# Gated cross-attention block followed by top-k routed expert feed-forward layer

A Trainium2 kernel in raw Bass, and a series of changes to it. Each change is traced through the code, then its result is given.

The kernel normalises `x` in four chunks of four 128-row tiles, attends over 1601 context rows, adds the gated result and normalises again, then routes 512 rows to each of eight experts and puts their outputs back. Attention runs as 16 units of 13 key tiles: PE multiplies, DVE reduces each row's maximum over 16 tiles per unit, ACT moves PSUM results to SBUF, and Pool makes most of the first and second norms and most of the three-part splits of the projections. PSUM has eight banks: 0 to 2 rotate for ACT, 3 to 6 for DVE, and bank 7 (`PV`) holds the value transposes of group 0 and the attention sums. Every order between engines is a counted semaphore: `s_mv1` counts chunks of first-norm statistics, `s_rows` split blocks, `s_mm` and `s_mr` maximum tiles. After the units come the threshold search, the ranking and the expert loop with its gathers and scatters.

## The inputs

The reference program's inputs, by name, type and shape:

~~~text
x: float32 [1, 2048, 256]
ctx_1024: float32 [1, 1601, 256]
g_xattn: float32 [1]
g_ffn: float32 [1]
L0_xattn_Wq: float32 [256, 32]
L0_xattn_bq: float32 [32]
L0_xattn_Wk: float32 [256, 32]
L0_xattn_bk: float32 [32]
L0_xattn_Wv: float32 [256, 32]
L0_xattn_bv: float32 [32]
L0_xattn_Wo: float32 [32, 256]
L0_xattn_bo: float32 [256]
L0_ffn_router_w: float32 [256, 8]
L0_ffn_router_b: float32 [8]
L0_ffn_w1: float32 [8, 256, 1024]
L0_ffn_b1: float32 [8, 1024]
L0_ffn_w2: float32 [8, 1024, 256]
L0_ffn_b2: float32 [8, 256]
~~~

## The kernel

This version passes the check below. Parts that the changes do not touch are left out, as marked.

~~~python
from contextlib import ExitStack
import numpy as np
import concourse.bass as bass
from concourse import mybir
F32 = mybir.dt.float32
F32R = mybir.dt.float32r
BF16 = mybir.dt.bfloat16
U16 = mybir.dt.uint16
I32 = mybir.dt.int32
U32 = mybir.dt.uint32
ALU = mybir.AluOpType
ACT = mybir.ActivationFunctionType
AX = mybir.AxisListType
P = 128
S = 2048
D = 256
KEYS = 1601
NH = 8
HD = 4
E = 8
TOPK = 512
FF = 1024
EPS = 1e-5
SCALE = 1.0 / np.sqrt(np.float32(D / NH))
QT = S // P
NC = 4
CT = QT // NC
CW = CT * P
NKT = -(-KEYS // P)
FULLKT = KEYS // P
KREST = KEYS - FULLKT * P
HG = 4
NG = NH // HG
KB = [(0, 512), (512, 512), (1024, 512), (1536, KREST)]
NKB = len(KB) * NG
MAXW = 401
MAXSTEP = 400
QUARTERS = 4
UQ = 2
UW = UQ * P
PARTS = CT // UQ
PER_CHUNK = NG * PARTS
UNITS = NC * PER_CHUNK
TILES = UQ * 2 * QUARTERS
LEAD = 4
PROBS = 6
ROW_V = 28
KROW_M = 24
HALF_BITS = 15
DIGIT = 3
WAYS = 1 << DIGIT
STEPS = HALF_BITS // DIGIT
SPLIT_T = 8
BIG = 4096.0
KD = D // P
NF = FF // P
UP_BANKS = (3, 4, 7)
NT = TOPK // P
PAIRS = NF // 2
LAG = 2
STEPS_F = NF - LAG
DOWN = STEPS_F + NT
C_ID, C_LOW, C_GRP = 0, 128, 256
C_MASK = 384
C_HEAD = 389
C_PT = 391
C_ONE = C_PT + 2 * QT
C_ALL = C_ONE + 128
C_IOTA = C_ALL
C_END = C_IOTA + P
# ... lines 71 to 92 left out
def build(nc, x, ctxt, g_x, g_f, Wq, bq, Wk, bk, Wv, bv, Wo, bo, rw, rb, w1, b1, w2, b2, cf, cdigits, out, x2d):
# ... lines 94 to 101 left out
    with es:
        def sb(name, shape, dt=F32):
            return es.enter_context(nc.sbuf_tensor(name, shape, dt))
        def sem(name):
            return es.enter_context(nc.semaphore(name))
# ... lines 107 to 126 left out
        def ar(name, shape, dt=F32):
            return arena.enter_context(nc.sbuf_tensor(name, shape, dt))
# ... lines 129 to 167 left out
        with nc.sbuf_tensor("ctx_sb", [P, NKT, D], F32) as ctx_sb, nc.sbuf_tensor("ctxT", [P, KD, KEYS], F32) as ctxT:
# ... lines 169 to 203 left out
        runs = sb("runs", [P, 2, E, QT])
        offs = sb("offs", [P, 2, E])
        posr = sb("posr", [P, 2, E * QT])
        res = sb("res", [P, E, QT])
        dat = sb("dat", [P, E, QT, 5], BF16)
        gsum = sb("gsum", [P, NT])
        gall = sb("gall", [P, E, NT])
        idx_new = sb("idx_new", [P, NT], U32)
        idx_get = sb("idx_get", [P, NT], U32)
        idx_mid = sb("idx_mid", [P, NT], U32)
        idx_put = sb("idx_put", [P, NT], U32)
        ps = es.enter_context(nc.psum_tensor("ps", [P, 8, 512], F32))
        PV, JOB = 7, 2
        CTX_BANKS = (0, 1, 3, 6)
        job = ps[:, JOB, :]
        s_cst, s_wts, s_gate, s_rwts, s_b1, s_b2 = [sem(n) for n in ("consts_in", "weights_in", "gates_in", "router_in", "b1_in", "b2_in")]
        s_x = [sem(f"x_in{c}") for c in range(NC)]
        s_ctx = [sem(f"ctx_in{c}") for c in range(4)]
        s_zero, s_wrep, s_tg, s_bob, s_bf = [sem(n) for n in ("zeroed", "weights_spread", "tanh_done", "bo_scaled", "consts_cast")]
        s_biasp, s_bias = sem("bias_psum"), sem("bias_ready")
        s_ct, s_ctt, s_ctt1 = sem("ctx_transposed"), sem("ctx_taken_low_half"), sem("ctx_taken_high_half")
        s_kp = sem("k_projected")
        s_v, s_vp = sem("v_transposed"), sem("v_ready")
        s_st1, s_mv1, s_ve1, s_rs1, s_xn = [sem(n) for n in ("ln1_stats", "ln1_mean_var", "ln1_var_eps", "ln1_rstd", "ln1_out")]
        s_st2, s_mv2, s_ve2, s_rs2, s_x2 = [sem(n) for n in ("ln2_stats", "ln2_mean_var", "ln2_var_eps", "ln2_rstd", "ln2_out")]
        s_xb = sem("x_plus_bo")
# ... lines 230 to 257 left out
        def kt_rows(kt):
            return P if kt < FULLKT else KREST
        def at_least(eng, s, n):
            if isinstance(n, int) and n <= 0:
                return
            eng.wait_ge(s, n)
        def apart(eng, s, n):
            at_least(eng, s, n)
            if not isinstance(n, int):
                eng.nop(nofuse=True)
        def unit(u):
            c, r = divmod(u, PER_CHUNK)
            return c, r // PARTS, r % PARTS, r
        def tiles_by(u, i):
            if u == 0:
                return TILES + (tiles_by(1, -1) - TILES) * (i + 1) // (2 * NKT)
            return min(TILES * UNITS, TILES * (u + 1) + TILES * (i + 1 + 2 * LEAD) // (2 * NKT))
        def act_bank(n):
            return n % 3
        def dve_bank(n):
            return 3 + 2 * (n % 2)
        def band(p):
            return slice(64 * p, 64 * p + 64)
        PLACE = 10
        O_THIS, O_LAST, BACK_AT, WO_AT = (2, 4), (0, 4), (0, 7), ((0, 10), (0, 12))
        XN_AT, Q_AT = ((0, 9), (0, 11)), ((1, 3), (1, 6))
        X2_AT, ROUTER_AT = ((2, 6), (2, 8)), ((2, 10), (2, 12))
        LAST = NC - 1
        HALF_O, HALF_BACK, HALF_WO, HALF_B1, HALF_X2, HALF_ROUTER = [(UNITS - 1, k) for k in (2, 3, 5, 8, 10, 12)]
        def part_of(c, half):
            return c if c < LAST else LAST + half
        def o_part(c, g, half):
            return NG * c + g + (half if (c, g) == (LAST, 1) else 0)
        def part_tiles(c, half):
            return range(CT) if c < LAST else range(UQ * half, UQ * half + UQ)
        LN1_AT, LN2_AT = ((0, 0), (0, 1), (0, 2), (0, 3)), ((1, 2), (1, 3), (1, 4), (1, 5))
        FIRST_VALUES, FIRST_KEYS, FIRST_QUERIES = (2, 6, 10, 13), (3, 7), 11
        BLOCKS = [("k", j, 0) for j in range(4)] + [("q", 0, 0)] + [("k", j, 1) for j in range(4)] + [("q", 0, 1)]
        def rows_of(c, g):
            return BLOCKS.index(("q", 0, g)) + 1 if c == 0 else NKB + NG * c + g + 1
        def split_rest(eng, op, n, half, w):
            apart(eng, s_rows, n)
            apart(eng, s_c1, n + 1)
            apart(eng, s_xf, n + 1)
            op.tensor_tensor(t1[:, 0:w], xf[:, half, 0:w], c1[:, 0:w], ALU.add).then_inc(s_t1, 1)
        def split_rows(eng, op, n, w, dst):
            apart(eng, s_c2, n + 1)
            op.tensor_tensor(dst, t1[:, 0:w], c2[:, 0:w], ALU.add).then_inc(s_rows, 1)
        @block.sync
        def _(sp):
# ... lines 308 to 317 left out
            sp.dma_start(ctx_sb[0:KREST, FULLKT, :], ctxt[0, FULLKT * P:KEYS, :]).then_inc(s_ctx[3], 16)
            for c in range(1, NC):
                sp.dma_start(xs[:, CT * c:CT * c + CT, :], x_v[:, CT * c:CT * c + CT, :]).then_inc(s_x[c], 16)
            for j, g in enumerate((g_x, g_f)):
# ... lines 322 to 329 left out
            def load_w1(e, half):
                a = FF // 2 * half
                sp.dma_start(w1raw[:, :, a:a + FF // 2], w1_v[:, e, :, a:a + FF // 2]).then_inc(s_w1in[half], 16)
            def load_w2(e, half):
                a = NF // 2 * half
                sp.dma_start(w2raw[:, a:a + NF // 2, :], w2_v[:, e, a:a + NF // 2, :]).then_inc(s_w2in[half], 16)
# ... lines 336 to 349 left out
            for e in range(1, E):
# ... lines 351 to 355 left out
                for half in range(2):
# ... lines 357 to 359 left out
                    load_w2(e, half)
            sp.wait_ge(s_out1, 16 * (NC + 1))
            sp.wait_ge(s_x2st, 16 * (NC + 2))
            sp.wait_ge(s_put, 16 * NT * E)
        @block.gpsimd
        def _(pool):
# ... lines 366 to 373 left out
            def rstd(c, mv, rs, s_mv, s_ve, s_rs):
                pool.wait_ge(s_mv, c + 1)
                nc.gpsimd.tensor_scalar(rs, mv, EPS, None, ALU.add).then_inc(s_ve, 1)
                pool.wait_ge(s_ve, c + 1)
                nc.gpsimd.tensor_tensor(rs, rs, mhalfp[:, 0:rs.shape[1]], ALU.pow).then_inc(s_rs, 1)
            def rstd_1(c):
                rstd(c, mv1[:, CT * c:CT * c + CT, 1], rstd1[:, CT * c:CT * c + CT], s_mv1, s_ve1, s_rs1)
            def rstd_2(c, half=0):
                ts = part_tiles(c, half)
                rstd(part_of(c, half), mv2[:, ts[0]:ts[-1] + 1, 1], rstd2[:, ts[0]:ts[-1] + 1], s_mv2, s_ve2, s_rs2)
            def add_rb(c):
                pool.wait_ge(s_rwts, 64)
                pool.wait_ge(s_lgr, 2 * (c + 1))
                rows = lg[:, CT * c:CT * c + CT, :]
                nc.gpsimd.tensor_tensor(rows, rows, rbb[:, :].unsqueeze(1).to_broadcast([P, CT, E]), ALU.add).then_inc(s_lg, 1)
            def add_bo(c):
                apart(pool, s_xn, c + 1)
                nc.gpsimd.tensor_tensor(xs[:, bass.ts(c, CT), :], xs[:, bass.ts(c, CT), :],
                                        bob[:, :].unsqueeze(1).to_broadcast([P, CT, D]), ALU.add).then_inc(s_xb, 1)
            def add_wo(c):
                pool.wait_ge(s_xb, c + 1)
                pool.wait_ge(s_wt, 2 * (c + 1))
                rows = xs[:, CT * c:CT * c + CT, :]
                nc.gpsimd.tensor_tensor(rows, rows, x2[:, :, :], ALU.add).then_inc(s_x1, 1)
            rstd_1(0)
            for b, (lo, w) in enumerate(KB):
                split_rest(pool, nc.gpsimd, 5 + b, (5 + b) % 2, w)
                pool.wait_ge(s_kpad0, 4)
                at_least(pool, s_kpad1, b - 1)
                split_rows(pool, nc.gpsimd, 5 + b, w, krows[:, b % 2, 0:w])
            split_rest(pool, nc.gpsimd, 9, 1, CW)
            split_rows(pool, nc.gpsimd, 9, CW, qrows[:, 1, 0:CW])
            rstd_1(1)
            rstd_1(2)
            pool.wait_ge(s_bob, 1)
            add_bo(0)
            def ln1_apply(c):
                at_least(pool, s_T, KD * c)
                pool.wait_ge(s_rs1, c + 1)
                for t in range(CT):
                    n = CT * c + t
                    last = nc.gpsimd.tensor_scalar(xn[:, t, :], xs[:, n, :], mv1[:, n, 0:1], rstd1[:, n:n + 1],
                                                   ALU.subtract, ALU.mult)
                last.then_inc(s_xn, 1)
            def ln2_apply(c):
                at_least(pool, s_X, KD * c)
# ... lines 420 to 429 left out
                    nc.gpsimd.tensor_copy(w1h[:, :, a:a + 2 * P], w1raw[:, :, a:a + 2 * P]).then_inc(s_w1h, 1)
                    pool.wait_ge(s_w2in[pair // 2], 16)
                    nc.gpsimd.tensor_copy(w2h[:, f:f + 2, :], w2raw[:, f:f + 2, :]).then_inc(s_w2h, 1)
                    pool.wait_ge(s_w1h, pair + 1)
                    nc.gpsimd.tensor_tensor(w1l[:, :, a:a + 2 * P], w1raw[:, :, a:a + 2 * P],
                                            w1h[:, :, a:a + 2 * P].bitcast(F32), ALU.subtract).then_inc(s_w1l, 1)
                    pool.wait_ge(s_w2h, pair + 1)
                    nc.gpsimd.tensor_tensor(w2l[:, f:f + 2, :], w2raw[:, f:f + 2, :],
                                            w2h[:, f:f + 2, :].bitcast(F32), ALU.subtract).then_inc(s_w2l, 1)
            for c in range(NC):
                n = NKB + NG * (c + 1)
                if c + 1 < NC:
                    if c + 1 == NC - 1:
                        rstd_1(c + 1)
                    ln1_apply(c + 1)
                    add_bo(c + 1)
                if c > 0:
                    add_wo(c - 1)
                if c + 1 < NC:
                    for g in range(NG):
                        split_rest(pool, nc.gpsimd, n + g, g, CW)
                        split_rows(pool, nc.gpsimd, n + g, CW, qrows[:, g, CW * (c + 1):CW * (c + 2)])
                if c > 0:
                    rstd_2(c - 1)
                    ln2_apply(c - 1)
# ... lines 455 to 470 left out
            def keep_put(e):
                at_least(pool, s_put, 16 * NT * e)
                apart(pool, s_im, e + 1)
                nc.gpsimd.tensor_copy(idx_put[:, :], idx_mid[:, :]).then_inc(s_ip, 1)
                apart(pool, s_ip, e + 1)
            def keep_mid(e):
                for t in range(NT):
                    pool.wait_ge(s_gat[t], 16 * (e + 1))
                nc.gpsimd.tensor_copy(idx_mid[:, :], idx_get[:, :]).then_inc(s_im, 1)
                apart(pool, s_im, e + 1)
# ... lines 481 to 493 left out
            nc.gpsimd.tensor_tensor(dat[:, :, :, 4], res[:, :, :], dat[:, :, :, 3], ALU.subtract).then_inc(s_dat, 1)
            pool.wait_ge(s_x2st, 16 * (NC + 2))
            gather(0)
            keep_mid(0)
            gather(1)
            pool.wait_ge(s_out1, 16 * (NC + 1))
            for e in range(E):
                keep_put(e)
# ... lines 502 to 507 left out
        def _(act):
            def take(dst, src, s):
                return nc.scalar.activation(dst, src, ACT.Copy).then_inc(s, 1)
            def qk_bias(n, half, kind, g, w, bank, s_ready, cnt_ready):
# ... lines 512 to 520 left out
                nc.scalar.activation(xf[:, half, 0:w], ps[:, bank, 0:w], ACT.Identity, bias=bias).then_inc(s_xf, 1)
            def take_v(j, g, bank=PV):
                tiles, w = (4, P) if j < 3 else (1, KREST)
                if (j, g) == (0, 0):
                    act.wait_ge(s_zero, 4)
                act.wait_ge(s_v, 4 * g + j + 1)
                for t in range(tiles):
                    last = nc.scalar.activation(vp[0:w, 4 * j + t, g, :, 0:HD],
                                                ps[0:w, bank, P * t:P * t + P].rearrange("p (h r) -> p h r", h=HG)[:, :, ROW_V:], ACT.Copy)
                last.then_inc(s_vp, 1)
            def split_middle(n, kind, w):
                at_least(act, s_rows, n)
                act.wait_ge(s_t1, n + 1)
                mask = C_MASK + 2 * (kind == "k") + 1
                nc.scalar.activation(c2[:, 0:w], t1[:, 0:w], ACT.Copy, scale=cst[:, mask:mask + 1]).then_inc(s_c2, 1)
            act.wait_ge(s_cst, 16)
            nc.scalar.activation(ident_bf[:, :], ident, ACT.Copy).then_inc(s_bf, 1)
            for j in range(4):
                act.wait_ge(s_ct, KD * j + 1)
# ... lines 540 to 565 left out
            def next_bank():
                taken[0] += 1
                return act_bank(taken[0] - 1)
# ... lines 569 to 586 left out
            def take_o(u):
                c, g, h, r = unit(u)
                act.wait_ge(s_pv, NKT * (u + 1))
                at_least(act, s_S, NG * (c - 1) + g + 1)
                take(osb[:, g, UW * h:UW * h + UW], ps[:, PV, 0:UW], s_o)
            def q_full(u):
                c, g, h, r = unit(u)
                act.wait_ge(s_mpl, u + 1)
                at_least(act, s_sc, 2 * NKT * (u + 1 - PER_CHUNK))
                take(qfull[:, g, UW * h:UW * h + UW], ps[:, next_bank(), 0:UW], s_qf)
# ... lines 597 to 602 left out
            def take_N(c, half, bank):
                act.wait_ge(s_N, part_of(c, half) + 1)
                ts = part_tiles(c, half)
                a, b = P * ts[0], P * ts[-1] + P
                take(onT[:, a:b], ps[0:NH * HD, bank, a:b], s_Nt)
            def take_X(c, k, bank):
                act.wait_ge(s_X, KD * c + k + 1)
                take(x2T[:, k, :], ps[:, bank, :], s_Xt)
            def take_X_half(half, bank):
                act.wait_ge(s_X, KD * LAST + half + 1)
                take(x2T[:, :, UW * half:UW * half + UW], ps[:, bank, :].rearrange("p (k q) -> p k q", k=KD), s_Xt)
            def take_L(c, half, bank):
                act.wait_ge(s_R, 2 * c + half + 1)
                t = CT * c + UQ * half
                take(lg[:, t:t + UQ, :], ps[:, bank, 0:UQ * E].rearrange("p (t e) -> p t e", e=E), s_lgr)
            def take_xn(c, k, bank):
                act.wait_ge(s_T, KD * c + k + 1)
                take(xnT[:, k, :], ps[:, bank, :], s_Tt)
# ... lines 621 to 651 left out
            def w1_high(e, pair):
                a = 2 * P * pair
                act.wait_ge(s_w1in[pair // 2], 16 * (e + 1))
                act.wait_ge(s_w1l, PAIRS * (e - 1) + pair + 1)
                take(w1h[:, :, a:a + 2 * P], w1raw[:, :, a:a + 2 * P], s_w1h)
# ... lines 657 to 661 left out
            def rows_high(e):
                for k in range(KD):
                    act.wait_ge(s_tr, KD * e + k + 1)
                    take(tokh[:, k, :], ps[:, 1 + k, :], s_th)
# ... lines 666 to 685 left out
        def _(dve):
            chain = [0]
            def link(ins):
                chain[0] += 1
                ins.then_inc(s_dve, 1)
                dve.wait_ge(s_dve, chain[0])
# ... lines 692 to 716 left out
            nc.vector.tensor_scalar(biasqk[:, NG:2 * NG], job[:, NG:2 * NG], cst[:, C_MASK + 4:C_MASK + 5], None,
                                    ALU.add).then_inc(s_bias, 1)
            def ln1_stats(c, t):
                if t == 0:
                    dve.wait_ge(s_x[c], 16)
                last = nc.vector.bn_stats(stats1[:, CT * c + t, :], xs[:, CT * c + t, :])
                if t == CT - 1:
                    last.then_inc(s_st1, 1)
            def ln1_aggr(c):
                dve.wait_ge(s_st1, c + 1)
                for t in range(CT * c, CT * c + CT):
                    last = nc.vector.bn_aggr(mv1[:, t, :], stats1[:, t, :])
                last.then_inc(s_mv1, 1)
# ... lines 730 to 734 left out
            def ln2_stats(c, t):
                half = t // UQ if c == LAST else 0
                ts = part_tiles(c, half)
                if t == ts[0]:
                    dve.wait_ge(s_x1, part_of(c, half) + 1)
                last = nc.vector.bn_stats(stats2[:, t, :], xs[:, CT * c + t, :])
                if t == ts[-1]:
                    last.then_inc(s_st2, 1)
            def ln2_aggr(c, half=0):
                dve.wait_ge(s_st2, part_of(c, half) + 1)
                for t in part_tiles(c, half):
                    last = nc.vector.bn_aggr(mv2[:, t, :], stats2[:, t, :])
                last.then_inc(s_mv2, 1)
# ... lines 748 to 753 left out
            def split(n, half, w, mask, dst):
                split_rest(dve, nc.vector, n, half, w)
                dve.wait_ge(s_t1, n + 1)
                nc.vector.tensor_scalar(c2[:, 0:w], t1[:, 0:w], cst[:, C_MASK + mask + 1:C_MASK + mask + 2], None, ALU.mult).then_inc(s_c2, 1)
                split_rows(dve, nc.vector, n, w, dst)
            def take_ctx(j):
                w = KB[j][1]
                dve.wait_ge(s_ct, KD * j + 2)
                nc.vector.tensor_copy(ctxT[:, 1, 512 * j:512 * j + w], ps[:, CTX_BANKS[(KD * j + 1) % 4], 0:w]).then_inc(s_ctt1, 1)
            for t in range(CT):
                ln1_stats(0, t)
            take_ctx(0)
            ln1_aggr(0)
            take_ctx(1)
            ln1_apply_first()
            for j in range(4):
                if j < 2:
                    take_ctx(2 + j)
                lo, w = KB[j]
                split(j, j % 2, w, 2, krows[:, j % 2, 0:w])
                dve.wait_ge(s_rows, j + 1)
                for b in range(2):
                    last = nc.vector.tensor_scalar(kpad[:, 0, b, lo:lo + w], krows[:, j % 2, 0:w],
                                                   cst[:, C_HEAD + b:C_HEAD + b + 1], None, ALU.mult)
                last.then_inc(s_kpad0, 1)
                if j == 0:
                    for t in range(CT):
                        ln1_stats(1, t)
                if j == 1:
                    ln1_aggr(1)
                    ln1_stats(2, 0)
                if j == 2:
                    for t in range(1, CT):
                        ln1_stats(2, t)
            ln1_aggr(2)
            split(4, 0, CW, 0, qrows[:, 0, 0:CW])
            taken = [0]
            def next_bank():
                taken[0] += 1
                return dve_bank(taken[0] - 1)
            def max_tile(n):
                u, j = divmod(n, TILES)
                t, a, kq = j // (2 * QUARTERS), j // QUARTERS % 2, j % QUARTERS
                dve.wait_ge(s_mm, n + 1)
                b = next_bank()
                nc.vector.tensor_reduce(mquart[:, u % 2, t, a, :, kq], ps[:, b:b + 2, 0:MAXW], AX.X, ALU.max).then_inc(s_mr, 1)
                if j == TILES - 1:
                    max_parts(u)
            def max_parts(u):
                dve.wait_ge(s_mr, TILES * (u + 1))
                at_least(dve, s_mpl, u)
                def spread(t, row):
                    return t[:, :, :, row].rearrange("p t (b a) -> p t a b", a=2)
                nc.vector.tensor_reduce(spread(mparts, KROW_M), mquart[:, u % 2, :, :, :, :], AX.X, ALU.max, negate=True)
                nc.vector.tensor_reduce(nmax[:, :, :].rearrange("p t (b a) -> p t a b", a=2), mquart[:, u % 2, :, :, :, :], AX.X, ALU.max,
                                        negate=True).then_inc(s_nm, 1)
                dve.wait_ge(s_nm, u + 1)
                nc.vector.tensor_tensor(mparts[:, :, :, KROW_M + 1], nmax[:, :, :], mparts[:, :, :, KROW_M], ALU.subtract).then_inc(s_mp, 1)
            def normalise(c, g, half, bank):
                n, ts = o_part(c, g, half), part_tiles(c, half) if g == 1 else range(CT)
                a, b = ts[0], ts[-1] + 1
                sums = ps[:, bank, :].rearrange("p (t h r) -> p t h r", t=CT, h=HG)
# ... lines 816 to 820 left out
                nc.vector.tensor_tensor(on[:, a:b, g, :, :], sums[:, a:b, :, 0:HD],
                                        rec[:, a:b, :].unsqueeze(3).to_broadcast([P, b - a, HG, HD]), ALU.mult).then_inc(s_on, 1)
            def residual_half(half, bank):
                dve.wait_ge(s_W, 2 * LAST + half + 1)
# ... lines 825 to 838 left out
            def w2_split(e, pair):
                f, n = 2 * pair, PAIRS * e + pair + 1
                dve.wait_ge(s_w2in[pair // 2], 16 * (e + 1))
                dve.wait_ge(s_dn, DOWN * (e - 1) + (DOWN if pair == PAIRS - 1 else f + 2))
                nc.vector.tensor_copy(w2h[:, f:f + 2, :], w2raw[:, f:f + 2, :]).then_inc(s_w2h, 1)
                dve.wait_ge(s_w2h, n)
                nc.vector.tensor_tensor(w2l[:, f:f + 2, :], w2raw[:, f:f + 2, :],
                                        w2h[:, f:f + 2, :].bitcast(F32), ALU.subtract).then_inc(s_w2l, 1)
            def take_L_half(half, bank):
                dve.wait_ge(s_R, 2 * LAST + half + 1)
                t = CT * LAST + UQ * half
                nc.vector.tensor_tensor(lg[:, t:t + UQ, :], ps[:, bank, 0:UQ * E].rearrange("p (t e) -> p t e", e=E),
                                        rbb[:, :].unsqueeze(1).to_broadcast([P, UQ, E]), ALU.add).then_inc(s_lg, 1)
            def take_b1(bank):
                dve.wait_ge(s_b1p, 1)
                nc.vector.tensor_copy(b1T[:, :], ps[:, bank, 0:E * NF]).then_inc(s_b1t, 1)
            dve.wait_ge(s_zero, 2)
            for n in range(TILES):
                max_tile(n)
                if n == 10:
                    dve.wait_ge(s_tg, 1)
                    nc.vector.tensor_scalar(bob[:, :], bob[:, :], tg[:, 0:1], None, ALU.mult).then_inc(s_bob, 1)
            dve.wait_ge(s_rwts, 64)
            for u in range(UNITS):
                c, g, h, r = unit(u)
                for kt in range(NKT):
                    for p in range(2):
                        i = 2 * kt + p
                        for n in range(tiles_by(u, i - 1), tiles_by(u, i)):
                            max_tile(n)
                    if (r, kt) == O_THIS:
                        normalise(c, 0, 0, next_bank())
                    if c > 0 and (r, kt) == O_LAST:
                        normalise(c - 1, 1, 0, next_bank())
                    if c > 0 and (r, kt) in LN2_AT:
                        ln2_stats(c - 1, LN2_AT.index((r, kt)))
                    if c > 0 and (r, kt - 1) == LN2_AT[-1]:
                        ln2_aggr(c - 1)
                    if c + 1 == NC - 1 and (r, kt) in LN1_AT:
                        ln1_stats(c + 1, LN1_AT.index((r, kt)))
                    if c + 1 == NC - 1 and (r, kt - 1) == LN1_AT[-1]:
                        ln1_aggr(c + 1)
                    if (u, kt) == (UNITS - 1, 0):
                        nc.vector.tensor_copy(low_bf[:, :], cst[:, C_LOW:C_LOW + P])
                        nc.vector.tensor_copy(ones_bf[:, :], cst[:, C_ONE:C_ONE + P])
                        nc.vector.tensor_copy(iota_b[:, :], cst[:, C_IOTA:C_IOTA + P])
                    if (u, kt) == HALF_O:
                        normalise(LAST, 1, 0, next_bank())
                    if (u, kt) == HALF_WO:
                        residual_half(0, next_bank())
                        second_norm_half(0)
                    if (u, kt) == HALF_B1:
                        take_b1(next_bank())
# ... lines 892 to 896 left out
            take_L_half(1, 2)
            dve.wait_ge(s_lg, NC + 1)
            dve.wait_ge(s_out1, 16 * (NC + 1))
            dve.wait_ge(s_x2st, 16 * (NC + 2))
            link(nc.vector.tensor_reduce(rmax[:, :], lg[:, :, :], AX.X, ALU.max))
            nc.vector.tensor_tensor(rex[:, :, :], lg[:, :, :], rmax[:, :].unsqueeze(2).to_broadcast([P, QT, E]),
                                    ALU.subtract).then_inc(s_rd, 1)
            nc.vector.memset(met[:, 0, 0, :], 0.0)
# ... lines 905 to 912 left out
            def search_step(n, src, thr_to):
# ... lines 914 to 916 left out
                for a, b in ((0, SPLIT_T), (SPLIT_T, QT)):
                    nc.vector.tensor_tensor(ge[:, :, a:b, :], src[:, a:b, :].unsqueeze(1).to_broadcast([P, WAYS - 1, b - a, E]),
                                            cand[:, :, :].unsqueeze(2).to_broadcast([P, WAYS - 1, b - a, E]), ALU.is_ge).then_inc(s_cmp, 1)
                beside_counts(n)
                dve.wait_ge(s_tot, n + 1)
# ... lines 922 to 940 left out
            def by_t(a):
                return a.unsqueeze(1).to_broadcast([P, QT, E])
# ... lines 943 to 966 left out
            def onehots(e, q):
# ... lines 968 to 970 left out
                nc.vector.tensor_tensor(onehot[:, :, a:a + NT], iota_x[:, :, a:a + NT],
                                        pos_row[:, n:n + NT].unsqueeze(1).to_broadcast([P, P, NT]), ALU.is_equal).then_inc(s_oh, 1)
            def hits(e):
                at_least(dve, s_sl, e)
                nc.vector.tensor_tensor(hit[:, :, :], pos_tile[:, QT * e:QT * e + QT].unsqueeze(2).to_broadcast([P, QT, NT]),
                                        iota_b[:, 0:NT].unsqueeze(1).to_broadcast([P, QT, NT]), ALU.is_equal).then_inc(s_hit, 1)
                dve.wait_ge(s_hit, e + 1)
                nc.vector.tensor_tensor(dat_hit[:, :, :, :], dat[:, e, :, :].unsqueeze(2).to_broadcast([P, QT, NT, 5]),
                                        hit[:, :, :].unsqueeze(3).to_broadcast([P, QT, NT, 5]), ALU.mult).then_inc(s_dh, 1)
            ch = chain[0]
            def slots(e):
# ... lines 982 to 985 left out
                with nc.allow_low_precision(reason="the sum of two whole numbers below 2048 is exact"):
                    nc.vector.tensor_reduce((idx_get if e == 0 else idx_new)[:, :], got[:, :, 0:2], AX.X, ALU.add).then_inc(s_idx, 1)
                nc.vector.tensor_reduce(gsum[:, :], got[:, :, 2:5], AX.X, ALU.add).then_inc(s_slt, 1)
                dve.wait_ge(s_slt, e + 1)
                nc.vector.tensor_scalar(gall[:, e, :], gsum[:, :], tg[:, 1:2], None, ALU.mult)
            def rows_low(e):
                for k in range(KD):
                    dve.wait_ge(s_th, KD * e + k + 1)
                    nc.vector.tensor_tensor(tokl[:, k, :], ps[:, 1 + k, :], tokh[:, k, :].bitcast(F32), ALU.subtract).then_inc(s_tl, 1)
# ... lines 995 to 1026 left out
        def _(pe):
# ... lines 1028 to 1032 left out
            def k_project(j, g, bank, ks=range(KD)):
                lo, w = KB[j]
                pe.wait_ge(s_ctt, 4 if g else j + 1)
                pe.wait_ge(s_ctt1, 4 if g else j + 1)
                for k in ks:
                    last = mm(ps[:, bank, 0:w], wkr[:, k, g, :], ctxT[:, k, lo:lo + w], start=(k == 0), stop=(k == KD - 1))
                if k == KD - 1:
                    last.then_inc(s_kp, 1)
            def transpose_v(j, g, bank=PV):
                n = BLOCKS.index(("k", j, g))
                tiles, w = (4, P) if j < 3 else (1, KREST)
# ... lines 1044 to 1054 left out
            def q_project(c, g, bank, ks=range(KD)):
                pe.wait_ge(s_Tt, KD * (c + 1))
                for k in ks:
                    last = mm(ps[:, bank, :], wqr[:, k, g, :], xnT[:, k, :], start=(k == 0), stop=(k == KD - 1))
                if k == KD - 1:
                    last.then_inc(s_Q, 1)
# ... lines 1061 to 1087 left out
            def next_act(reader):
                n = len(act_readers)
                if n >= 3:
                    pe.wait_ge(*act_readers[n - 3])
                act_readers.append(reader)
                return act_bank(n)
# ... lines 1094 to 1099 left out
            def max_tile(n):
                u, j = divmod(n, TILES)
                c, g, h, r = unit(u)
                t, a, kq = j // (2 * QUARTERS), j // QUARTERS % 2, j % QUARTERS
                if j == 0 and h == 0:
                    pe.wait_ge(s_rows, rows_of(c, g))
                if n < 4:
                    pe.wait_ge(s_kpad0, n + 1)
                    pe.wait_ge(s_xf, 4)
                if (c, g, h, j) == (0, 1, 0, 0):
                    pe.wait_ge(s_kpad1, 4)
                bank = next_dve((s_mr, n + 1))
                lo, q = MAXSTEP * kq, CW * c + UW * h + P * t
                for b in range(2):
                    last = mm(ps[:, bank + b, 0:MAXW], qrows[band(b), g, q:q + P], kpad[band(b), g, a, lo:lo + MAXW], start=True, stop=True)
                last.then_inc(s_mm, 1)
            def place_max(u):
                c, g, h, r = unit(u)
                q = CW * c + UW * h
                pe.wait_ge(s_mp, u + 1)
                bank = next_act((s_qf, u + 1))
                mm(ps[:, bank, 0:UW], ident_bf[:, :], qrows[:, g, q:q + UW], start=True, stop=False, skip_group_check=True)
                for t in range(UQ):
                    last = mm(ps[:, bank, P * t:P * t + P], mparts[:, t, :, :].rearrange("p h r -> p (h r)"), ident_bf[:, :],
                              start=False, stop=True, skip_group_check=True)
                last.then_inc(s_mpl, 1)
# ... lines 1126 to 1144 left out
            def transpose_o(c, g, half, bank):
                n = PER_CHUNK * c + PARTS * (g + 1)
                pe.wait_ge(s_o, n - 1 + half if (c, g) == (LAST, 1) else n)
                for t in part_tiles(c, half) if g == 1 else range(CT):
                    last = nc.tensor.transpose(ps[:, bank, P * t:P * t + P], osb[:, g, P * t:P * t + P], ident)
                last.then_inc(s_S, 1)
            def transpose_back(c, half, bank):
                pe.wait_ge(s_on, o_part(c, 1, half) + 1)
                for t in part_tiles(c, half):
                    last = nc.tensor.transpose(ps[0:NH * HD, bank, P * t:P * t + P],
                                               on[:, t, :, :, :].rearrange("p g h d -> p (g h d)"), ident)
                last.then_inc(s_N, 1)
            def wo(c, half, bank):
                pe.wait_ge(s_Nt, part_of(c, half) + 1)
                for t in range(UQ * half, UQ * half + UQ):
                    last = mm(ps[:, bank, D * (t % 2):D * (t % 2) + D], onT[:, P * t:P * t + P], wo_sb[:, :], start=True, stop=True)
                last.then_inc(s_W, 1)
            def transpose_x2(c, k, bank):
# ... lines 1163 to 1166 left out
            def transpose_x2_half(half, bank):
                pe.wait_ge(s_x2, LAST + half + 1)
                for k in range(KD):
                    for i, t in enumerate(part_tiles(LAST, half)):
                        last = nc.tensor.transpose(ps[:, bank, UW * k + P * i:UW * k + P * i + P], x2[:, t, P * k:P * k + P], ident)
                last.then_inc(s_X, 1)
            def route(out_t, t):
                for k in range(KD):
                    last = mm(out_t, x2T[:, k, P * t:P * t + P], rw_sb[:, k, :], start=(k == 0), stop=(k == KD - 1))
                return last
            def router(c, half, bank):
                pe.wait_ge(s_Xt, KD * LAST + half + 1 if c == LAST else KD * (c + 1))
                for i in range(UQ):
                    last = route(ps[:, bank, E * i:E * i + E], UQ * half + i)
                last.then_inc(s_R, 1)
            k_project(0, 1, next_act((s_xf, 6)))
            k_project(1, 1, next_act((s_xf, 7)))
            for n in range(TILES):
                max_tile(n)
                if n in FIRST_VALUES:
                    j = FIRST_VALUES.index(n)
                    if j == 0:
                        pe.wait_ge(s_xf, 5)
                    transpose_v(j, 1, next_act((s_vp, 5 + j)))
                if n == FIRST_KEYS[0]:
                    third = next_act((s_xf, 8))
                    k_project(2, 1, third, (0,))
                if n == FIRST_KEYS[0] + 1:
                    k_project(2, 1, third, (1,))
                if n == FIRST_KEYS[1]:
                    k_project(3, 1, next_act((s_xf, 9)))
                if n == FIRST_QUERIES:
                    queries = next_act((s_xf, 10))
                    q_project(0, 1, queries, (0,))
                if n == FIRST_QUERIES + 1:
                    q_project(0, 1, queries, (1,))
            pe.wait_ge(s_bf, 1)
            pe.wait_ge(s_rwts, 64)
            place_max(0)
            for u in range(UNITS):
                c, g, h, r = unit(u)
                pe.wait_ge(s_qf, u + 1)
                if (c, r) == (0, PARTS):
                    pe.wait_ge(s_vp, len(KB) * NG)
                for kt in range(NKT):
                    for n in range(tiles_by(u, 2 * kt - 1), tiles_by(u, 2 * kt)):
                        max_tile(n)
                    scores(u, kt, 0)
                    scores(u, kt, 1)
                    for n in range(tiles_by(u, 2 * kt), tiles_by(u, 2 * kt + 1)):
                        max_tile(n)
                    if kt > 1:
# ... lines 1219 to 1229 left out
                    if c > 0 and (r, kt) in WO_AT:
                        half = WO_AT.index((r, kt))
                        wo(c - 1, half, next_act((s_wt, 2 * (c - 1) + half + 1)))
                    if c + 1 < NC and (r, kt) in XN_AT:
                        k = XN_AT.index((r, kt))
                        transpose_xn(c + 1, k, next_act((s_Tt, KD * (c + 1) + k + 1)))
# ... lines 1236 to 1251 left out
                        pe.wait_ge(s_b1, 16)
                        nc.tensor.transpose(ps[:, next_dve((s_b1t, 1)), 0:E * NF], b1_sb[:, :],
                                            cst[0:E * NF, C_ID:C_ID + E * NF]).then_inc(s_b1p, 1)
                    if (u, kt) == HALF_X2:
                        transpose_x2_half(0, next_act((s_Xt, KD * LAST + 1)))
                    if (u, kt) == HALF_ROUTER:
                        router(LAST, 0, next_dve((s_lg, LAST + 1)))
            for k in range(NKT - 2, NKT):
                pv(UNITS - 1, k)
            pe.wait_ge(s_ex, 2 * NKT * UNITS)
            for reader in act_readers[-3:] + dve_readers[-2:]:
                pe.wait_ge(*reader)
            transpose_o(LAST, 1, 1, 3)
            transpose_back(LAST, 1, 4)
            wo(LAST, 1, 5)
            transpose_x2_half(1, 0)
            router(LAST, 1, 2)
            for n in range(2 * STEPS):
                for t in range(QT):
                    if t % SPLIT_T == 0:
                        pe.wait_ge(s_cmp, 2 * n + t // SPLIT_T + 1)
                    last = mm(ps[:, 1, 0:(WAYS - 1) * E], ones_bf[:, :], ge[:, :, t, :], start=(t == 0), stop=(t == QT - 1))
                last.then_inc(s_tot, 1)
            pe.wait_ge(s_gteq, 2)
            mm(ps[:, 3, 0:2 * P], low_bf[:, :], gteq[:, :, :].rearrange("p j n -> p (j n)"), start=True, stop=False, skip_group_check=True)
            mm(ps[:, 3, P:2 * P], ones_bf[:, :], gteq[:, 0, :], start=False, stop=True, skip_group_check=True).then_inc(s_rank, 1)
            pe.wait_ge(s_dat, 4)
            def fill_slots(e):
                pe.wait_ge(s_dh, e + 1)
                at_least(pe, s_slt, e)
                for t in range(QT):
                    if t % NT == 0:
                        pe.wait_ge(s_oh, QT // NT * e + t // NT + 1)
                    last = mm(ps[:, 0, 0:5 * NT], onehot[:, :, t], dat_hit[:, t, :, :].rearrange("p s j -> p (s j)"),
                              start=(t == 0), stop=(t == QT - 1))
                last.then_inc(s_sl, 1)
            def transpose_rows(e):
                at_least(pe, s_tl, KD * e)
                for t in range(NT):
                    pe.wait_ge(s_gat[t], 16 * (e + 1))
                    for k in range(KD):
                        last = nc.tensor.transpose(ps[:, 1 + k, P * t:P * t + P], toks[:, t, P * k:P * k + P], ident)
                        if t == NT - 1:
                            last.then_inc(s_tr, 1)
            fill_slots(0)
            fill_slots(1)
            transpose_rows(0)
            def up(e, f):
                n = NF * e + f
                pe.wait_ge(s_w1h, PAIRS * e + f // 2 + 1)
                pe.wait_ge(s_w1l, PAIRS * e + f // 2 + 1)
                at_least(pe, s_hf, n - 2)
                terms = [(w, r, k) for k in range(KD) for w, r in ((w1h, tokh), (w1l, tokh), (w1h, tokl))]
                for m, (w, r, k) in enumerate(terms):
                    if f == 0:
                        pe.wait_ge(s_tl if r is tokl else s_th, KD * e + k + 1)
                    last = mm(ps[:, UP_BANKS[f % 3], :], w[:, k, P * f:P * f + P], r[:, k, :], start=(m == 0), stop=(m == len(terms) - 1))
                last.then_inc(s_W1, 1)
            def down(e, f, t):
                out_t = ps[:, 5 + t // 2, D * (t % 2):D * (t % 2) + D]
                for m, (h, w) in enumerate(((h1h, w2h), (h1h, w2l), (h1l, w2h))):
                    last = mm(out_t, h[:, f, P * t:P * t + P], w[:, f, :], start=(f == 0 and m == 0 and t % 2 == 0),
                              stop=(f == NF - 1 and m == 2), skip_group_check=True)
                return last
            def down_ready(e, f):
                pe.wait_ge(s_w2h, PAIRS * e + f // 2 + 1)
                pe.wait_ge(s_w2l, PAIRS * e + f // 2 + 1)
                pe.wait_ge(s_hl, NF * e + f + 1)
# ... lines 1320 to 1339 left out
INS = ["x", "ctx_1024", "g_xattn", "g_ffn", "L0_xattn_Wq", "L0_xattn_bq", "L0_xattn_Wk", "L0_xattn_bk", "L0_xattn_Wv",
       "L0_xattn_bv", "L0_xattn_Wo", "L0_xattn_bo", "L0_ffn_router_w", "L0_ffn_router_b", "L0_ffn_w1", "L0_ffn_b1",
       "L0_ffn_w2", "L0_ffn_b2"]
def kernel(**inputs):
# ... lines 1344 to 1348 left out
    args = [nc.dram_tensor(n, a.shape, mybir.dt.from_np(a.dtype), kind="ExternalInput").ap() for n, a in arrays.items()]
    out = nc.dram_tensor("out", (1, S, D), F32, kind="ExternalOutput").ap()
    x2d = nc.dram_tensor("x2_rows", (S, D), F32, kind="Internal").ap()
# ... lines 1352 to 1355 left out
~~~

## The check

Each version is built for the chip and then run in the instruction-level simulator with its race detector on. The run must end, and the outputs must be finite and agree with the reference within bounds. A version can fail by a data race (a PSUM bank conflict among them), a semaphore race, a deadlock, NaN or inf, wrong values, a read of memory that it has not written, or a refusal by the build. The simulator fills memory that was never written with NaN and refuses most reads of bytes that still belong to an earlier tile.

## Change 1, to the kernel above

~~~diff
--- before.py
+++ after.py
@@ -213,7 +213,7 @@
         idx_mid = sb("idx_mid", [P, NT], U32)
         idx_put = sb("idx_put", [P, NT], U32)
         ps = es.enter_context(nc.psum_tensor("ps", [P, 8, 512], F32))
-        PV, JOB = 7, 2
+        PV, JOB, SPARE = 7, 2, 7
         CTX_BANKS = (0, 1, 3, 6)
         job = ps[:, JOB, :]
         s_cst, s_wts, s_gate, s_rwts, s_b1, s_b2 = [sem(n) for n in ("consts_in", "weights_in", "gates_in", "router_in", "b1_in", "b2_in")]
@@ -292,6 +292,7 @@
             return range(CT) if c < LAST else range(UQ * half, UQ * half + UQ)
         LN1_AT, LN2_AT = ((0, 0), (0, 1), (0, 2), (0, 3)), ((1, 2), (1, 3), (1, 4), (1, 5))
         FIRST_VALUES, FIRST_KEYS, FIRST_QUERIES = (2, 6, 10, 13), (3, 7), 11
+        FIRST_WORK = (2, 3, 4, 6, 7, 10, 11, 12, 13)
         BLOCKS = [("k", j, 0) for j in range(4)] + [("q", 0, 0)] + [("k", j, 1) for j in range(4)] + [("q", 0, 1)]
         def rows_of(c, g):
             return BLOCKS.index(("q", 0, g)) + 1 if c == 0 else NKB + NG * c + g + 1
@@ -404,7 +405,6 @@
             split_rest(pool, nc.gpsimd, 9, 1, CW)
             split_rows(pool, nc.gpsimd, 9, CW, qrows[:, 1, 0:CW])
             rstd_1(1)
-            rstd_1(2)
             pool.wait_ge(s_bob, 1)
             add_bo(0)
             def ln1_apply(c):
@@ -439,7 +439,7 @@
             for c in range(NC):
                 n = NKB + NG * (c + 1)
                 if c + 1 < NC:
-                    if c + 1 == NC - 1:
+                    if c > 0:
                         rstd_1(c + 1)
                     ln1_apply(c + 1)
                     add_bo(c + 1)
@@ -776,16 +776,6 @@
                     last = nc.vector.tensor_scalar(kpad[:, 0, b, lo:lo + w], krows[:, j % 2, 0:w],
                                                    cst[:, C_HEAD + b:C_HEAD + b + 1], None, ALU.mult)
                 last.then_inc(s_kpad0, 1)
-                if j == 0:
-                    for t in range(CT):
-                        ln1_stats(1, t)
-                if j == 1:
-                    ln1_aggr(1)
-                    ln1_stats(2, 0)
-                if j == 2:
-                    for t in range(1, CT):
-                        ln1_stats(2, t)
-            ln1_aggr(2)
             split(4, 0, CW, 0, qrows[:, 0, 0:CW])
             taken = [0]
             def next_bank():
@@ -859,6 +849,9 @@
                     dve.wait_ge(s_tg, 1)
                     nc.vector.tensor_scalar(bob[:, :], bob[:, :], tg[:, 0:1], None, ALU.mult).then_inc(s_bob, 1)
             dve.wait_ge(s_rwts, 64)
+            for t in range(CT):
+                ln1_stats(1, t)
+            ln1_aggr(1)
             for u in range(UNITS):
                 c, g, h, r = unit(u)
                 for kt in range(NKT):
@@ -874,9 +867,9 @@
                         ln2_stats(c - 1, LN2_AT.index((r, kt)))
                     if c > 0 and (r, kt - 1) == LN2_AT[-1]:
                         ln2_aggr(c - 1)
-                    if c + 1 == NC - 1 and (r, kt) in LN1_AT:
+                    if 0 < c < LAST and (r, kt) in LN1_AT:
                         ln1_stats(c + 1, LN1_AT.index((r, kt)))
-                    if c + 1 == NC - 1 and (r, kt - 1) == LN1_AT[-1]:
+                    if 0 < c < LAST and (r, kt - 1) == LN1_AT[-1]:
                         ln1_aggr(c + 1)
                     if (u, kt) == (UNITS - 1, 0):
                         nc.vector.tensor_copy(low_bf[:, :], cst[:, C_LOW:C_LOW + P])
@@ -1179,8 +1172,14 @@
                 for i in range(UQ):
                     last = route(ps[:, bank, E * i:E * i + E], UQ * half + i)
                 last.then_inc(s_R, 1)
+            def keep_busy(n):
+                for _ in range(n):
+                    mm(ps[:, SPARE, :].rearrange("p (r c) -> p r c", c=P), ident_bf[:, :], ident_bf[:, :].unsqueeze(1).to_broadcast([P, 4, P]), start=True, stop=True)
             k_project(0, 1, next_act((s_xf, 6)))
             k_project(1, 1, next_act((s_xf, 7)))
+            pe.wait_ge(s_bf, 1)
+            pe.wait_ge(s_vp, len(KB))
+            keep_busy(7)
             for n in range(TILES):
                 max_tile(n)
                 if n in FIRST_VALUES:
@@ -1200,9 +1199,12 @@
                     q_project(0, 1, queries, (0,))
                 if n == FIRST_QUERIES + 1:
                     q_project(0, 1, queries, (1,))
-            pe.wait_ge(s_bf, 1)
+                if n not in FIRST_WORK:
+                    keep_busy(2)
+            keep_busy(6)
             pe.wait_ge(s_rwts, 64)
             place_max(0)
+            keep_busy(2)
             for u in range(UNITS):
                 c, g, h, r = unit(u)
                 pe.wait_ge(s_qf, u + 1)
@@ -1262,16 +1264,22 @@
             for reader in act_readers[-3:] + dve_readers[-2:]:
                 pe.wait_ge(*reader)
             transpose_o(LAST, 1, 1, 3)
+            keep_busy(3)
             transpose_back(LAST, 1, 4)
+            keep_busy(3)
             wo(LAST, 1, 5)
+            keep_busy(16)
             transpose_x2_half(1, 0)
+            keep_busy(3)
             router(LAST, 1, 2)
+            keep_busy(13)
             for n in range(2 * STEPS):
                 for t in range(QT):
                     if t % SPLIT_T == 0:
                         pe.wait_ge(s_cmp, 2 * n + t // SPLIT_T + 1)
                     last = mm(ps[:, 1, 0:(WAYS - 1) * E], ones_bf[:, :], ge[:, :, t, :], start=(t == 0), stop=(t == QT - 1))
                 last.then_inc(s_tot, 1)
+                keep_busy(9 if n == STEPS - 1 else 5)
             pe.wait_ge(s_gteq, 2)
             mm(ps[:, 3, 0:2 * P], low_bf[:, :], gteq[:, :, :].rearrange("p j n -> p (j n)"), start=True, stop=False, skip_group_check=True)
             mm(ps[:, 3, P:2 * P], ones_bf[:, :], gteq[:, 0, :], start=False, stop=True, skip_group_check=True).then_inc(s_rank, 1)
~~~

The change moves the first-norm statistics of chunks 1 and 2 later, moves `rstd_1(2)` into the Pool loop, and adds `keep_busy` matmuls on `ident_bf` into bank 7. Two things are to be checked: whether `s_st1` and `s_mv1` reach each count in chunk order without a circular wait, and whether bank 7 holds no value that `take_v` or `take_o` has yet to read when `keep_busy` writes it.

DVE runs `ln1_aggr(0)` first; after the 16 opening tiles, chunk 1 takes `s_st1` and `s_mv1` to 2. `0 < c < LAST` then places chunk 2 in unit 4 and chunk 3 in unit 8, for counts 3 and 4. Pool asks in that order: 2 at `rstd_1(1)`, 3 in iteration 1. Before waiting for 3 it has finished iteration 0, whose splits bring `s_rows` from 10 to 12. Every tile below 128 needs at most `rows_of(1, 1)`, which is 12, and PE first calls `transpose_xn` for chunk 2 in unit 4 at `kt` 9, so DVE reaches unit 4, `kt` 4, without chunk 2, and no circle forms.

Bank 7 serves `take_v` for group 0, four increments of `s_vp`; `pe.wait_ge(s_vp, len(KB))` asks for those 4 before `keep_busy(7)`. Group 1 uses `next_act` banks 0 to 2, and maximum tiles use 3 to 6. No call stands inside the unit loop. Afterwards `transpose_o(LAST, 1, 1, 3)` waits for `s_o` at 16, so all sixteen `take_o` reads are done. The next user, `up`, follows on PE, where the Trainium skill's TensorE page has matmuls complete in program order.

Verdict: it passes the check.

Result: the version passed the check.

## Change 2, to the kernel above

~~~diff
--- before.py
+++ after.py
@@ -859,6 +859,9 @@
                     dve.wait_ge(s_tg, 1)
                     nc.vector.tensor_scalar(bob[:, :], bob[:, :], tg[:, 0:1], None, ALU.mult).then_inc(s_bob, 1)
             dve.wait_ge(s_rwts, 64)
+            for t in range(CT):
+                ln1_stats(1, t)
+            ln1_aggr(1)
             for u in range(UNITS):
                 c, g, h, r = unit(u)
                 for kt in range(NKT):
@@ -874,9 +877,9 @@
                         ln2_stats(c - 1, LN2_AT.index((r, kt)))
                     if c > 0 and (r, kt - 1) == LN2_AT[-1]:
                         ln2_aggr(c - 1)
-                    if c + 1 == NC - 1 and (r, kt) in LN1_AT:
+                    if 0 < c < LAST and (r, kt) in LN1_AT:
                         ln1_stats(c + 1, LN1_AT.index((r, kt)))
-                    if c + 1 == NC - 1 and (r, kt - 1) == LN1_AT[-1]:
+                    if 0 < c < LAST and (r, kt - 1) == LN1_AT[-1]:
                         ln1_aggr(c + 1)
                     if (u, kt) == (UNITS - 1, 0):
                         nc.vector.tensor_copy(low_bf[:, :], cst[:, C_LOW:C_LOW + P])
~~~

The change adds `ln1_stats` and `ln1_aggr` for chunk 1 before the unit loop and for chunk 2 inside it, keeping the earlier calls for both chunks. Two things are to be checked: whether `s_mv1` at `c + 1` means that chunk `c`'s `mv1` is written when `rstd_1(c)` reads it, and whether the added accesses to `xs` and `mv1` are ordered against `ln1_apply` and `add_bo`.

`s_st1` and `s_mv1` both stand at 3 when DVE enters the added lines, since the kept calls cover chunks 0, 1 and 2. The added `ln1_aggr(1)` makes `s_mv1` 4, the count that `rstd_1(3)` asks for, although chunk 3's statistics belong to unit 8. The count no longer names its chunk, but Pool meets that only in iteration 2.

`rstd_1(1)` asks for 2, long given, so no line orders `ln1_apply(1)` and `add_bo(1)` against the repeated reads of `xs` and writes of `mv1`. Pool reaches them behind block 9, whose projection PE ends after tile 12, and behind `add_bo(0)`.

What breaks first needs DVE alone. Four repeated `bn_stats` rewrite chunk 1's rows of `stats1`, and the last raises `s_st1` to 4. `dve.wait_ge(s_st1, c + 1)` asks for 2, already met, so the first `bn_aggr` reads a row just rewritten with no wait on its writer. The Trainium skill's VectorE page says the drain does not make a same-engine read-after-write safe: `stats1` is a data race.

Verdict: it fails with a data race.

Result: the version failed with a data race.

~~~text
RaceCondition: Single-core race (core 0)
READ(stats1) without proper synchronization with prior op WRITE(stats1) which is DVE instruction #98, but this READ is only synchronized with DVE instructions through #96.
Prior Instruction I-2726 : DVE BNStats wait:S[x_in1]>=16 out=[dt.float32@stats1_set+24:[[96, 128], [1, 6]]] in=[dt.float32@xs_set+1024:[[4096, 128], [1, 256]]] 
Current Instruction I-2731 : DVE BNStatsAggregate wait:S[ln1_stats]>=2 out=[dt.float32@mv1_set+8:[[32, 128], [1, 2]]] in=[dt.float32@stats1_set+24:[[96, 128], [1, 6]]] 
~~~

## Change 3, on top of change 1

~~~diff
--- before.py
+++ after.py
@@ -849,9 +849,6 @@
                     dve.wait_ge(s_tg, 1)
                     nc.vector.tensor_scalar(bob[:, :], bob[:, :], tg[:, 0:1], None, ALU.mult).then_inc(s_bob, 1)
             dve.wait_ge(s_rwts, 64)
-            for t in range(CT):
-                ln1_stats(1, t)
-            ln1_aggr(1)
             for u in range(UNITS):
                 c, g, h, r = unit(u)
                 for kt in range(NKT):
@@ -867,9 +864,9 @@
                         ln2_stats(c - 1, LN2_AT.index((r, kt)))
                     if c > 0 and (r, kt - 1) == LN2_AT[-1]:
                         ln2_aggr(c - 1)
-                    if 0 < c < LAST and (r, kt) in LN1_AT:
+                    if c + 1 == NC - 1 and (r, kt) in LN1_AT:
                         ln1_stats(c + 1, LN1_AT.index((r, kt)))
-                    if 0 < c < LAST and (r, kt - 1) == LN1_AT[-1]:
+                    if c + 1 == NC - 1 and (r, kt - 1) == LN1_AT[-1]:
                         ln1_aggr(c + 1)
                     if (u, kt) == (UNITS - 1, 0):
                         nc.vector.tensor_copy(low_bf[:, :], cst[:, C_LOW:C_LOW + P])
@@ -1283,6 +1280,7 @@
             pe.wait_ge(s_gteq, 2)
             mm(ps[:, 3, 0:2 * P], low_bf[:, :], gteq[:, :, :].rearrange("p j n -> p (j n)"), start=True, stop=False, skip_group_check=True)
             mm(ps[:, 3, P:2 * P], ones_bf[:, :], gteq[:, 0, :], start=False, stop=True, skip_group_check=True).then_inc(s_rank, 1)
+            keep_busy(15)
             pe.wait_ge(s_dat, 4)
             def fill_slots(e):
                 pe.wait_ge(s_dh, e + 1)
@@ -1301,8 +1299,12 @@
                         last = nc.tensor.transpose(ps[:, 1 + k, P * t:P * t + P], toks[:, t, P * k:P * k + P], ident)
                         if t == NT - 1:
                             last.then_inc(s_tr, 1)
+                    if e == 0:
+                        keep_busy(3)
             fill_slots(0)
+            keep_busy(6)
             fill_slots(1)
+            keep_busy(4)
             transpose_rows(0)
             def up(e, f):
                 n = NF * e + f
~~~

The change removes the chunk 1 `ln1_stats` and `ln1_aggr` calls, restricts the in-loop ones to `c + 1 == NC - 1`, and adds `keep_busy` calls from the rank matmuls to `transpose_rows(0)`. Two things are to be checked: whether `ident_bf` still owns its bytes at each added `keep_busy`, and whether `s_mv1` reaches every count that `rstd_1` waits for, with that chunk's `mv1` written.

The added `keep_busy` calls stand after the rank matmuls, so PE issues them only once all 16 units and the threshold search are behind it. They read `ident_bf` only if PE gets that far, which the second place settles.

In the version it starts from, `s_mv1` gets 1 from `ln1_aggr(0)`, 2 from the call before the unit loop, then 3 and 4 inside it. The diff deletes the second, and `c + 1 == NC - 1` holds only for `c` 2, which deletes the third. What remains is chunk 0 and, in unit 8, chunk 3. Pool's `rstd_1(1)` waits for 2 ahead of its loop and parks.

Behind it lie `ln1_apply(1)` and the splits of blocks 10 and 11, so `s_xn` and `s_rows` stop at 1 and 10. PE calls `transpose_xn` for chunk 1 in unit 0 at `kt` 9, with 31 tiles made; if that does not hold it, tile 64 does, which asks `s_rows` for 11. DVE needs tile 31 through `s_mm` in unit 0 and tile 64 in unit 2, so it never arrives at unit 8, the sole source of another `s_mv1`. Pool waits on DVE, DVE on PE, PE on Pool: a deadlock, with no added `keep_busy` ever issued.

Verdict: it deadlocks.

Result: the version deadlocked.

~~~text
DeadlockException: Deadlock detected!
simulate(): machine quiescent with 44 timeline(s) still parked — deadlock:
  core 0 I-248: parked on SemWait { wait: SyncWait { sync_type: semaphore, id: 128, ant_name: Some("ln1_mean_var"), wait_mode: sem_ge_imm, wait_value: Some(2), wait_reg: None }, receive_overhead_ns: 35 }
  core 0 I-250: parked on DeviceAcquire { device: Engine { engine: Pool, component: WAIT_STAGE }, role: OTHER, parts: DeviceParts { mask: 65535, mode: 0 } }
  core 0 I-252: parked on DeviceAcquire { device: Engine { engine: Pool, component: WAIT_STAGE }, role: OTHER, parts: DeviceParts { mask: 65535, mode: 0 } }
  core 0 I-2736: parked on SemWait { wait: SyncWait { sync_type: semaphore, id: 150, ant_name: Some("max_scores"), wait_mode: sem_ge_imm, wait_value: Some(32), wait_reg: None }, receive_overhead_ns: 7 }
[cut]
~~~
